# A change to a kernel

A Trainium2 kernel in Tile for eight cores. Each change is traced through the code before it is run; then its result is given, and at the end why.

## The inputs

From the reference program:

~~~python
kernel_name = 'mk_seq_postln_d1_jaxref_r8_6734e9'
~~~

The reference program's inputs, by name, type and shape, before any split over the cores:

~~~text
L0_attn_x: bfloat16 [8, 256, 128]
L0_attn_Wq: bfloat16 [128, 128]
L0_attn_bq: bfloat16 [128]
L0_attn_Wk: bfloat16 [128, 8]
L0_attn_bk: bfloat16 [8]
L0_attn_Wv: bfloat16 [128, 8]
L0_attn_bv: bfloat16 [8]
L0_attn_Wo: bfloat16 [128, 128]
L0_attn_bo: bfloat16 [128]
L0_ffn_g1: bfloat16 [128]
L0_ffn_g2: bfloat16 [128]
L0_ffn_wq: bfloat16 [128, 1024]
L0_ffn_wk: bfloat16 [128, 256]
L0_ffn_wv: bfloat16 [128, 256]
L0_ffn_wo: bfloat16 [1024, 128]
L0_ffn_router_w: bfloat16 [128, 8]
L0_ffn_router_b: bfloat16 [8]
L0_ffn_w1: bfloat16 [8, 128, 256]
L0_ffn_w2: bfloat16 [8, 128, 256]
L0_ffn_w3: bfloat16 [8, 256, 128]
~~~

## The kernel

This version passes the check below. Parts that the changes do not touch are left out, as marked.

~~~python
import numpy as np
import concourse.bass as bass
import concourse.tile as tile
from concourse import mybir
F32 = mybir.dt.float32
F32R = mybir.dt.float32r
BF = mybir.dt.bfloat16
U32 = mybir.dt.uint32
ALU = mybir.AluOpType
ACTF = mybir.ActivationFunctionType
AX = mybir.AxisListType
def input_shard_spec():
    return {"L0_attn_x": (("core_a", "core_b", "hbm"), None, None)}
def _tables():
    t = np.arange(256, dtype=np.float32)
    fr = (1.0 / 10000.0 ** (np.arange(0, 8, 2, dtype=np.float32) / np.float32(8))).astype(np.float32)
    ang = (t[:, None] * fr[None, :]).astype(np.float32)
    s1, c1 = np.sin(ang), np.cos(ang)
    C1 = np.concatenate([c1, -c1], 1).reshape(2, 128, 8).transpose(1, 0, 2).reshape(128, 16)
    S1 = np.concatenate([s1, s1], 1).reshape(2, 128, 8).transpose(1, 0, 2).reshape(128, 16)
    th = (10000.0 ** (-np.arange(0, 64, 2, dtype=np.float32) / 64)).astype(np.float32)
    tk = np.outer(t, th).astype(np.float32)
    c2, s2 = np.cos(tk).T, np.sin(tk).T
    C2 = np.concatenate([c2, c2, c2, c2], 0)
    S2 = np.concatenate([-s2, s2, -s2, s2], 0)
    iota = np.tile(np.arange(8, dtype=np.float32)[None], (128, 1))
    return np.ascontiguousarray(np.concatenate([C1, S1, iota], 1).astype(np.float32)), np.ascontiguousarray(
        np.concatenate([C2, S2], 1).astype(np.float32)
    )
def kernel(tc, ins, outs):
    nc = tc.nc
    out = outs[0]
    A = {k[8:]: v for k, v in ins.items() if k.startswith("L0_attn_")}
    Fi = {k[7:]: v for k, v in ins.items() if k.startswith("L0_ffn_")}
    smallc, ropec = _tables()
    smallc_d = nc.inline_tensor(smallc, name="smallc")
    ropec_d = nc.inline_tensor(ropec, name="ropec")
    rmask_d = nc.inline_tensor(np.tril(np.ones((8, 8), np.float32), -1), name="rmask")
    from contextlib import ExitStack
    PE, ACT, DVE, POOL = mybir.EngineType.PE, mybir.EngineType.Activation, mybir.EngineType.DVE, mybir.EngineType.Pool
    NV = 96
    with ExitStack() as es:
        cp = es.enter_context(tc.sbuf_pool(name="const", bufs=1))
        wk_ = es.enter_context(tc.sbuf_pool(name="work", bufs=1))
        ppool = es.enter_context(tc.sbuf_pool(name="pp", bufs=4))
        psS = es.enter_context(tc.psum_pool(name="psS", bufs=2))
        psm = es.enter_context(tc.psum_pool(name="psm", bufs=1))
        def bank(i, shape, dt=F32, name="sm"):
            return psm.tile(shape, dt, tag="b%d" % i, name="%s_b%d" % (name, i))
        es.enter_context(tc.manual_schedule(engines={PE, ACT, DVE, POOL}))
        warmt = cp.tile([128, 512], BF, name="warmt")
        nc.vector.memset(warmt[:], 0.0)
        wps = bank(3, [128, 512], name="warm")
        def warm(n, cols=512):
            for _ in range(n):
                nc.tensor.matmul(wps[:, 0:cols], lhsT=warmt[:, 0:128], rhs=warmt[:, 0:cols], start=True, stop=True)
        x_sb = cp.tile([128, 2, 128], BF, name="x_sb")
        nc.sync.dma_start(out=x_sb[:], in_=A["x"].rearrange("o (q p) c -> p (o q) c", p=128))
        wall = cp.tile([128, 144], BF, name="wall")
        ball = cp.tile([1, 144], BF, name="ball")
        nc.scalar.dma_start(out=wall[:, 0:128], in_=A["Wq"][:, :])
        nc.sync.dma_start(out=wall[:, 128:136], in_=A["Wk"][:, :])
        nc.scalar.dma_start(out=wall[:, 136:144], in_=A["Wv"][:, :])
        nc.gpsimd.dma_start(out=ball[:, 0:128], in_=A["bq"][:].unsqueeze(0))
        nc.gpsimd.dma_start(out=ball[:, 128:136], in_=A["bk"][:].unsqueeze(0))
        nc.gpsimd.dma_start(out=ball[:, 136:144], in_=A["bv"][:].unsqueeze(0))
        sc_sb = cp.tile([128, 40], F32, name="sc_sb")
        nc.sync.dma_start(out=sc_sb[:], in_=smallc_d[:, :])
        C1 = sc_sb[:, 0:16].rearrange("p (q d) -> p q d", q=2)
        S1 = sc_sb[:, 16:32].rearrange("p (q d) -> p q d", q=2)
        iota = sc_sb[:, 32:40]
        wo1 = cp.tile([128, 128], BF, name="wo1")
        nc.sync.dma_start(out=wo1[:], in_=A["Wo"][:, :])
        bob = cp.tile([128, 128], BF, name="bob")
        nc.sync.dma_start(out=bob[:], in_=A["bo"][:].partition_broadcast(128))
        g1 = cp.tile([128, 1], BF, name="g1")
        nc.sync.dma_start(out=g1[:], in_=Fi["g1"][:].unsqueeze(1))
        wk2 = cp.tile([128, 256], BF, name="wk2")
        nc.sync.dma_start(out=wk2[:], in_=Fi["wk"][:, :])
        wq2 = cp.tile([128, 1024], BF, name="wq2")
        nc.sync.dma_start(out=wq2[:], in_=Fi["wq"][:, :])
        tab2 = cp.tile([128, 2, 256], F32, name="tab2")
        nc.sync.dma_start(out=tab2[:], in_=ropec_d[:, :].rearrange("p (a t) -> p a t", a=2))
        wv2 = cp.tile([128, 256], BF, name="wv2")
        nc.sync.dma_start(out=wv2[:], in_=Fi["wv"][:, :])
        wo2 = cp.tile([128, 8, 128], BF, name="wo2")
        nc.sync.dma_start(out=wo2[:], in_=Fi["wo"].rearrange("(k p) d -> p k d", p=128))
        g2 = cp.tile([128, 1], BF, name="g2")
        nc.sync.dma_start(out=g2[:], in_=Fi["g2"][:].unsqueeze(1))
        g2b = cp.tile([128, 128], BF, name="g2b")
        nc.sync.dma_start(out=g2b[:], in_=Fi["g2"][:].partition_broadcast(128))
        rw_b = cp.tile([128, 8], BF, name="rw_b")
        nc.sync.dma_start(out=rw_b[:], in_=Fi["router_w"][:, :])
        rbb = cp.tile([128, 8], BF, name="rbb")
        nc.sync.dma_start(out=rbb[:], in_=Fi["router_b"][:].partition_broadcast(128))
        pid = nc.sync.partition_id()
        rmask = cp.tile([1, 8], F32, name="rmask_sb")
        nc.sync.dma_start(out=rmask[:], in_=rmask_d[bass.ds(pid, 1), :])
        w1 = cp.tile([128, 8, 256], BF, name="w1")
        nc.sync.dma_start(out=w1[:], in_=Fi["w1"].rearrange("e d h -> d e h"))
        w2 = cp.tile([128, 8, 256], BF, name="w2")
        nc.sync.dma_start(out=w2[:], in_=Fi["w2"].rearrange("e d h -> d e h"))
        w3 = cp.tile([128, 8, 2, 128], BF, name="w3")
        nc.sync.dma_start(out=w3[:], in_=Fi["w3"].rearrange("e (c p) d -> p e c d", p=128))
        idf = cp.tile([128, 128], F32, name="idf")
        idb = cp.tile([128, 128], BF, name="idb")
        onesb = cp.tile([128, 128], BF, name="onesb")
        nc.vector.memset(onesb[:], 1.0)
# ... lines 109 to 114 stand in the diff
        nc.gpsimd.affine_select(out=ustr[:], in_=onesb[:], pattern=[[1, 128]], compare_op=ALU.is_gt, fill=0.0, base=0, channel_multiplier=-1)
        vst = wk_.tile([128, 2, NV], F32R, name="vst")
        vf = wk_.tile([128, 2, 8], F32, name="vf")
        nc.vector.memset(vst[:, :, 18:NV].bitcast(F32), 0.0)
        nc.vector.memset(vst[:, :, 16:18].bitcast(F32), 1.0)
        warm(6)
        xT = wk_.tile([128, 2, 128], BF, name="xT")
        pt = bank(0, [128, 2, 128], BF)
        for q in range(2):
            nc.tensor.transpose(pt[:, q, :], x_sb[:, q, :], idb[:])
        nc.vector.tensor_copy(xT[:], pt[:])
        R = wk_.tile([128, 2, 17, 8], F32, name="R")
        Rb = wk_.tile([128, 2, 17, 8], F32, name="Rb")
        pq = bank(1, [128, 2, 144])
        for q in range(2):
            nc.tensor.matmul(pq[:, q, :], lhsT=xT[:, q, :], rhs=wall[:], start=True, stop=False)
            nc.tensor.matmul(pq[:, q, :], lhsT=onesb[0:1, :], rhs=ball[:], start=False, stop=True)
        warm(4)
        qk = pq[:, :, 0:136].rearrange("p q (h d) -> p q h d", d=8)
        nc.scalar.copy(vf[:], pq[:, :, 136:144])
        nc.vector.tensor_tensor(out=R[:], in0=qk, in1=C1.unsqueeze(2).to_broadcast([128, 2, 17, 8]), op=ALU.mult)
        for a in range(2):
            nc.vector.tensor_tensor(out=Rb[:, :, :, 4 * a : 4 * a + 4], in0=qk[:, :, :, 4 - 4 * a : 8 - 4 * a], in1=S1[:, :, 0:4].unsqueeze(2).to_broadcast([128, 2, 17, 4]), op=ALU.mult)
        nc.vector.tensor_add(R[:], R[:], Rb[:])
        Q32 = wk_.tile([128, 2, 16, 4, 8], BF, name="Q32")
        K32 = wk_.tile([128, 2, 4, 4, 8], BF, name="K32")
        rq = [R[:, q, 0:16, :].unsqueeze(2).to_broadcast([128, 16, 2, 8]) for q in range(2)]
        rk = R[:, :, 16, :].unsqueeze(2).to_broadcast([128, 2, 8, 8])
        kv = K32[:].rearrange("p q c (b a) d -> p q (c b) a d", a=2)
        for q in range(2):
            nc.scalar.copy(Q32[:, q, :, 0:2, :], rq[q])
        nc.vector.tensor_copy(kv[:, :, :, 0, :], rk)
        nc.vector.tensor_tensor(out=kv[:, :, :, 1, :], in0=rk, in1=kv[:, :, :, 0, :], op=ALU.subtract)
        QT = wk_.tile([128, 4, 2, 128], BF, name="QT")
        KT = wk_.tile([128, 2, 128], BF, name="KT")
        pk = bank(0, [128, 2, 128], BF)
        for q in range(2):
            nc.tensor.transpose(pk[:, q, :], K32[:, q].rearrange("p c a d -> p (c a d)"), idb[:])
        for q in range(2):
            nc.vector.tensor_tensor(out=Q32[:, q, :, 2:4, :], in0=rq[q], in1=Q32[:, q, :, 0:2, :], op=ALU.subtract)
        nc.scalar.copy(KT[:], pk[:])
        nc.vector.tensor_copy(vst[:, :, 0:8], vf[:])
        nc.vector.tensor_tensor(out=vst[:, :, 8:16], in0=vf[:], in1=vst[:, :, 0:8].bitcast(F32), op=ALU.subtract)
        pqt = bank(1, [128, 4, 2, 128], BF)
        for j in range(4):
            for q in range(2):
                nc.tensor.transpose(pqt[:, j, q, :], Q32[:, q, 4 * j : 4 * j + 4].rearrange("p h a d -> p (h a d)"), idb[:])
        nc.vector.tensor_copy(QT[:, 0:1], pqt[:, 0:1])
        nc.scalar.copy(QT[:, 1:2], pqt[:, 1:2])
        nc.vector.tensor_copy(QT[:, 2:3], pqt[:, 2:3])
        nc.vector.tensor_copy(QT[:, 3:4], pqt[:, 3:4])
        warm(2)
        wq2s = cp.tile([128, 1024], BF, name="wq2s")
        wk2s = cp.tile([128, 256], BF, name="wk2s")
        g1f = cp.tile([128, 1], F32, name="g1f")
        g2f = cp.tile([128, 1], F32, name="g2f")
        xb = wk_.tile([128, 2, 128], F32, name="xb")
        onesf = cp.tile([1, 128], F32, name="onesf")
        mhalf = cp.tile([128, 2, 1], F32, name="mhalf")
        v2h = wk_.tile([128, 2, 4, 66], F32R, name="v2h")
        nc.vector.memset(v2h[:, :, :, 64:66].bitcast(F32), 1.0)
        nc.vector.memset(mhalf[:], -0.5)
        nc.vector.memset(onesf[:], 1.0)
        def swap_copy(eng, dst, src, h, d):
            dv = dst.rearrange("p (h a d) -> p h a d", a=2, d=d)
# ... lines 180 to 362 stand in the diff
        hTh = wk_.tile([128, 2, 128], BF, name="hTh")
        hTl = wk_.tile([128, 2, 128], BF, name="hTl")
        nc.scalar.mul(hTh[:], phs[:], g2f[:])
        st2 = wk_.tile([128, 2, 6], F32, name="st2")
        mv2 = wk_.tile([128, 2, 2], F32, name="mv2")
        for q in range(2):
            nc.vector.bn_stats(st2[:, q, :], h2[:, q, :])
        for q in range(2):
            nc.vector.bn_aggr(mv2[:, q, :], st2[:, q, :])
        ms2 = wk_.tile([128, 2, 1], F32, name="ms2")
        nc.vector.tensor_tensor(out=ms2[:], in0=mv2[:, :, 0:1], in1=mv2[:, :, 0:1], op=ALU.mult)
        nc.vector.scalar_tensor_tensor(out=ms2[:], in0=ms2[:], scalar=1e-6, in1=mv2[:, :, 1:2], op0=ALU.add, op1=ALU.add)
        rsqrt(ms2[:], ms2[:])
        nc.vector.scalar_tensor_tensor(out=hTl[:], in0=phs[:], scalar=g2f[:], in1=hTh[:], op0=ALU.mult, op1=ALU.subtract)
        pl = bank(2, [128, 2, 8], name="pl")
        for q in range(2):
            nc.tensor.matmul(pl[:, q, :], lhsT=hTh[:, q, :], rhs=rw_b[:], start=True, stop=False)
            nc.tensor.matmul(pl[:, q, :], lhsT=hTl[:, q, :], rhs=rw_b[:], start=False, stop=True)
        lg = wk_.tile([128, 2, 8], F32, name="lg")
        for q in range(2):
            nc.vector.scalar_tensor_tensor(out=lg[:, q, :], in0=pl[:, q, :], scalar=ms2[:, q, :], in1=rbb[:], op0=ALU.mult, op1=ALU.add)
        xf = wk_.tile([128, 2, 128], F32, name="xf")
        xfc = wk_.tile([128, 2, 128], BF, name="xfc")
        for q in range(2):
            nc.scalar.mul(xfc[:, q], h2[:, q], ms2[:, q, :])
        top = wk_.tile([128, 2, 8], F32, name="top")
        idx = wk_.tile([128, 2, 8], U32, name="idx")
        for q in range(2):
            nc.vector.max(top[:, q, :], lg[:, q, :])
        for q in range(2):
            nc.vector.max_index(idx[:, q, :], top[:, q, :], lg[:, q, :])
        idxf = wk_.tile([128, 2, 2], F32, name="idxf")
        nc.vector.tensor_copy(idxf[:], idx[:, :, 0:2])
        oh = wk_.tile([128, 2, 2, 8], BF, name="oh")
        iob = iota.unsqueeze(1).unsqueeze(1).to_broadcast([128, 2, 2, 8])
        nc.vector.tensor_tensor(out=oh[:], in0=idxf[:].unsqueeze(3).to_broadcast([128, 2, 2, 8]), in1=iob, op=ALU.is_equal)
        pxf = bank(3, [128, 2, 128], BF, name="pxf")
        for q in range(2):
            nc.tensor.transpose(pxf[:, q, :], xfc[:, q, :], idb[:])
        xfb = wk_.tile([128, 256], BF, name="xfb")
        nc.scalar.mul(xfb[:], pxf[:].rearrange("p q t -> p (q t)"), g2f[:])
        pc = bank(2, [128, 3, 16], name="pc")
        ohf = [oh[:, q].rearrange("p k e -> p (k e)") for q in range(2)]
        nc.tensor.matmul(pc[:, 2, :], lhsT=onesb[:], rhs=ohf[0], start=True, stop=False)
        nc.tensor.matmul(pc[:, 2, :], lhsT=onesb[:], rhs=ohf[1], start=False, stop=True)
        cnt = wk_.tile([1, 16], F32, name="cnt")
        nc.vector.tensor_copy(cnt[:], pc[0:1, 2, :])
        pc2 = bank(0, [128, 2, 16], name="pc2")
        nc.tensor.matmul(pc2[:, 0, :], lhsT=utri[:], rhs=ohf[0], start=True, stop=False)
        nc.tensor.matmul(pc2[:, 0, :], lhsT=ustr[:], rhs=ohf[1], start=False, stop=True)
        nc.tensor.matmul(pc2[:, 1, :], lhsT=utri[:], rhs=ohf[0], start=True, stop=False)
        nc.tensor.matmul(pc2[:, 1, :], lhsT=utri[:], rhs=ohf[1], start=False, stop=True)
        every = wk_.tile([1, 8, 16], F32, name="every")
        with tc.collective(replica_groups=[list(range(8))], shared_outs=[every[:]], sems=1) as cc:
            cc.remote_dma_broadcast_einops(every[:], cnt[:], remote_sem=cc.sems[0], repeat="R p f -> S p R f")
            cc.wait_inc(cc.sems[0], 16, acquire=[every[:]])
        hb = wk_.tile([128, 8, 2, 256], BF, name="hb")
        ysb = wk_.tile([128, 8, 2, 128], BF, name="ysb")
        ubs = {}
        def uw(e):
            pu = psS.tile([128, 2, 512], F32, tag="S", name="U")
            for c in range(2):
                for n, w in enumerate((w1, w2)):
                    nc.tensor.matmul(pu[:, n, 256 * c : 256 * c + 256], lhsT=w[:, e, 128 * c : 128 * c + 128], rhs=xfb[:], start=True, stop=True)
            ub = ppool.tile([128, 512], F32, name="ub", tag="ub")
            nc.scalar.copy(ub[:], pu[:, 0, :])
            nc.vector.tensor_tensor(out=ub[:], in0=ub[:], in1=pu[:, 1, :], op=ALU.mult)
            ubs[e] = ub
        def gel(e):
            nc.scalar.activation(hb[:, e], ubs.pop(e)[:].rearrange("p (c t) -> p c t", c=2), ACTF.Gelu)
        def ym(e):
            yp = bank(1 + 2 * (e % 2), [128, 2, 128], name="yp")
            for q in range(2):
                for c in range(2):
                    nc.tensor.matmul(yp[:, q, :], lhsT=hb[:, e, c, 128 * q : 128 * q + 128], rhs=w3[:, e, c, :], start=(c == 0), stop=(c == 1))
            (nc.vector.tensor_copy if e % 2 else nc.scalar.copy)(ysb[:, e], yp[:])
        loc = wk_.tile([128, 2, 2, 8], F32, name="loc")
        d01 = wk_.tile([128, 2, 1], F32, name="d01")
        sc = wk_.tile([128, 2, 2], F32, name="sc")
        e01 = wk_.tile([128, 2, 1], F32, name="e01")
        acc = wk_.tile([128, 2, 128], F32, name="acc")
        nc.vector.tensor_tensor(out=d01[:], in0=top[:, :, 1:2], in1=top[:, :, 0:1], op=ALU.subtract)
        nc.scalar.activation(e01[:], d01[:], ACTF.Exp)
        uw(0)
        nc.vector.tensor_copy(loc[:], pc2[:].rearrange("p q (k e) -> p q k e", k=2))
        nc.vector.tensor_tensor(out=loc[:, :, 1, :], in0=loc[:, :, 0, :], in1=loc[:, :, 1, :], op=ALU.add)
        nc.vector.tensor_scalar(out=d01[:], in0=e01[:], scalar1=1.0, scalar2=None, op0=ALU.add)
        nc.vector.reciprocal(sc[:, :, 0:1], d01[:])
        nc.vector.tensor_tensor(out=sc[:, :, 1:2], in0=sc[:, :, 0:1], in1=e01[:], op=ALU.mult)
        gel(0)
        uw(1)
        for q in range(2):
            nc.gpsimd.tensor_tensor(out=acc[:, q], in0=x1p[:, q], in1=h2[:, q], op=ALU.add)
# ... lines 456 to 462 left out
        nc.vector.tensor_tensor(out=evm[:], in0=every[:], in1=rmask[:].unsqueeze(2).to_broadcast([1, 8, 16]), op=ALU.mult)
        pre = wk_.tile([1, 2, 8], F32, name="pre")
        nc.vector.reduce_sum(pre[:].rearrange("p k e -> p (k e)"), evm[:].rearrange("p r f -> p f r"), axis=AX.X)
        nc.vector.tensor_tensor(out=pre[:, 1, :], in0=pre[:, 0, :], in1=pre[:, 1, :], op=ALU.add)
        pp = bank(2, [128, 16], name="ppre")
# ... lines 468 to 472 left out
        nc.vector.tensor_tensor(out=pos[:], in0=loc[:].rearrange("p q k e -> p q (k e)"), in1=pp[:].unsqueeze(1).to_broadcast([128, 2, 16]), op=ALU.add)
        em = wk_.tile([128, 2, 2, 8], F32, name="em")
        nc.vector.scalar_tensor_tensor(out=em[:].rearrange("p q k e -> p (q k e)"), in0=pos[:].rearrange("p q f -> p (q f)"), scalar=256.0, in1=oh[:].rearrange("p q k e -> p (q k e)"), op0=ALU.is_lt, op1=ALU.mult)
        emi = wk_.tile([128, 2, 2, 8], F32, name="emi")
        nc.vector.tensor_tensor(out=emi[:], in0=em[:], in1=iob, op=ALU.mult)
        tm = wk_.tile([128, 2, 2], F32, name="tm")
        asg = wk_.tile([128, 2, 2], F32, name="asg")
        nc.vector.reduce_sum(tm[:], em[:], axis=AX.X)
        nc.vector.reduce_sum(asg[:], emi[:], axis=AX.X)
        nc.vector.tensor_tensor(out=tm[:], in0=tm[:], in1=sc[:], op=ALU.mult)
# ... lines 483 to 485 left out
        nc.vector.tensor_tensor(out=wy[:], in0=tm[:, :, 0:1], in1=tm[:, :, 1:2], op=ALU.add)
# ... lines 487 to 490 left out
        for q in range(2):
            nc.vector.tensor_scalar(out=coef[:, q, :], in0=iota, scalar1=mm[:, q, :], scalar2=wy[:, q, :], op0=ALU.is_equal, op1=ALU.mult)
        wx = wk_.tile([128, 2, 1], F32, name="wx")
        nc.vector.tensor_tensor(out=wx[:], in0=sc[:, :, 0:1], in1=sc[:, :, 1:2], op=ALU.add)
        nc.vector.tensor_tensor(out=wx[:], in0=wx[:], in1=wy[:], op=ALU.subtract)
        dg = wk_.tile([128, 2, 8, 128], BF, name="dg")
        idb8 = idb[:].unsqueeze(1).to_broadcast([128, 8, 128])
        nc.gpsimd.tensor_tensor(out=dg[:, 1], in0=idb8, in1=coef[:, 1, :].unsqueeze(2).to_broadcast([128, 8, 128]), op=ALU.mult)
# ... lines 499 to 501 left out
        for q in range(2):
            nc.vector.scalar_tensor_tensor(out=xf[:, q], in0=h2[:, q], scalar=ms2[:, q, :], in1=g2b[:], op0=ALU.mult, op1=ALU.mult)
            nc.vector.scalar_tensor_tensor(out=acc[:, q], in0=xf[:, q], scalar=wx[:, q, :], in1=acc[:, q], op0=ALU.mult, op1=ALU.add)
# ... lines 505 to 507 left out
        nc.vector.tensor_tensor(out=dg[:, 0], in0=idb8, in1=coef[:, 0, :].unsqueeze(2).to_broadcast([128, 8, 128]), op=ALU.mult)
        gel(7)
        ym(6)
        yc = [bank(0, [128, 128], name="yc0"), bank(2, [128, 128], name="yc1")]
# ... lines 512 to 522 left out
        for q in range(2):
            nc.vector.tensor_tensor(out=acc[:, q], in0=acc[:, q], in1=yc[q][:], op=ALU.add)
        for q in range(2):
            nc.vector.bn_stats(st3[:, q, :], acc[:, q, :])
        for q in range(2):
            nc.vector.bn_aggr(mv3[:, q, :], st3[:, q, :])
        nc.vector.tensor_scalar(out=rs3[:], in0=mv3[:, :, 1:2], scalar1=1e-5, scalar2=None, op0=ALU.add)
        rsqrt(rs3[:], rs3[:])
        for q in range(2):
            nc.vector.tensor_scalar(out=fin[:, q], in0=acc[:, q], scalar1=mv3[:, q, 0:1], scalar2=rs3[:, q, :], op0=ALU.subtract, op1=ALU.mult)
        full = wk_.tile([128, 8, 256], BF, name="full")
        finv = fin[:].rearrange("p q d -> p (q d)")
        with tc.collective(replica_groups=[list(range(8))], shared_outs=[full[:]], sems=1) as cc:
            cc.remote_dma_broadcast_einops(full[:], finv, remote_sem=cc.sems[0], repeat="R p f -> S p R f")
            cc.wait_inc(cc.sems[0], 16, acquire=[full[:]])
        nc.sync.dma_start(out=out.rearrange("r (p two) d -> p r (two d)", two=2), in_=full[:])
~~~

## The check

Each version is built for the chip and then run in the instruction-level simulator with its race detector on. The run must end, and the outputs must be finite and agree with the reference within bounds. A version can fail by a data race, a semaphore race, a deadlock, NaN or inf, wrong values, a read of memory that it has not written, or a refusal by the build. The simulator fills memory that was never written with NaN and refuses most reads of bytes that still belong to an earlier tile. Tile gives a tile its slot at its first write; tiles of one tag take their slots in the order in which the code first writes them, while other ready work may be reordered; a deadlock over slots is found when the kernel is built.

## Change 1, to the kernel above

~~~diff
--- before.py
+++ after.py
@@ -109,6 +109,8 @@
         nc.vector.memset(idf[:], 0.0)
         nc.gpsimd.affine_select(out=idb[:], in_=idf[:], pattern=[[-1, 128]], compare_op=ALU.not_equal, fill=1.0, base=0, channel_multiplier=1)
         nc.gpsimd.affine_select(out=idf[:], in_=idf[:], pattern=[[-1, 128]], compare_op=ALU.not_equal, fill=1.0, base=0, channel_multiplier=1)
+        onescol = cp.tile([128, 1], F32, name="onescol")
+        nc.vector.memset(onescol[:], 1.0)
         utri = cp.tile([128, 128], BF, name="utri")
         ustr = cp.tile([128, 128], BF, name="ustr")
         nc.gpsimd.affine_select(out=utri[:], in_=onesb[:], pattern=[[1, 128]], compare_op=ALU.is_ge, fill=0.0, base=0, channel_multiplier=-1)
@@ -180,183 +182,236 @@
             sv = src.rearrange("p (h a d) -> p h a d", a=2, d=d)
             eng.tensor_copy(dv[:, :, 0, :], sv[:, :, 1, :])
             eng.tensor_copy(dv[:, :, 1, :], sv[:, :, 0, :])
-        o1 = wk_.tile([128, 2, 16, 8], F32, name="o1")
-        o1w = wk_.tile([128, 2, 16, 16], F32, name="o1w")
-        po = [bank(2, [128, 512]), bank(0, [128, 512])]
-        def score_chunk(ps, lhs, rhs):
-            for kb, lo, hi in ((0, 0, 256), (1, 256, 384)):
-                for i in range(2):
-                    nc.tensor.matmul(ps[:, i, lo:hi], lhsT=lhs(i, kb), rhs=rhs(i, kb), start=True, stop=True)
-        def exp_mask(ps, scale):
-            P = ppool.tile([128, 2, 384], F32R, name="P", tag="P")
-            nc.scalar.activation(P[:], ps[:, :, 0:384], ACTF.Exp, scale=scale)
-            for b in (0, 256):
-                pv = P[:, :, b : b + 128]
-                nc.gpsimd.affine_select(out=pv, in_=pv.bitcast(F32), pattern=[[0, 2], [1, 128]], compare_op=ALU.is_ge, fill=0.0, base=0, channel_multiplier=-1)
-            return P
-        Ps = {}
-        for s in range(8 + 2):
-            if s >= 2:
-                P = Ps.pop(s - 2)
-                for i in range(2):
-                    h = 2 * (s - 2) + i
-                    o_ = slice(18 * h, 18 * h + NV)
-                    nc.tensor.matmul(po[0][:, o_], lhsT=P[:, i, 0:128], rhs=vst[:, 0, :], start=True, stop=True)
-                    nc.tensor.matmul(po[1][:, o_], lhsT=P[:, i, 128:256], rhs=vst[:, 0, :], start=True, stop=False)
-                    nc.tensor.matmul(po[1][:, o_], lhsT=P[:, i, 256:384], rhs=vst[:, 1, :], start=False, stop=True)
-            if s < 8:
-                ps = psS.tile([128, 2, 512], F32, tag="S", name="S")
-                def lhs(i, kb, s=s):
-                    r = 32 * ((2 * s + i) % 4)
-                    return KT[r : r + 32, kb, :]
-                def rhs(i, kb, s=s):
-                    h = 2 * s + i
-                    r = 32 * (h % 4)
-                    return QT[r : r + 32, h // 4, kb:2, :].rearrange("p q t -> p (q t)")
-                score_chunk(ps, lhs, rhs)
-                Ps[s] = exp_mask(ps, float(1.0 / np.sqrt(8.0)))
-            if s == 2:
-                nc.vector.tensor_copy(g1f[:], g1[:])
-                nc.vector.tensor_copy(g2f[:], g2[:])
-                nc.vector.tensor_tensor(out=xb[:], in0=x_sb[:], in1=bob[:].unsqueeze(1).to_broadcast([128, 2, 128]), op=ALU.add)
-                swap_copy(nc.vector, wk2s[:], wk2[:], 4, 32)
-                swap_copy(nc.vector, wq2s[:], wq2[:], 16, 32)
-        warm(4)
-        rec1 = wk_.tile([128, 2, 16, 1], F32, name="rec1")
-        for q in range(2):
-            pv = po[q][:, 0:288].rearrange("p (h d) -> p h d", d=18)
-            nc.vector.reciprocal(rec1[:, q], pv[:, :, 16:17])
-            nc.vector.tensor_tensor(out=o1w[:, q], in0=pv[:, :, 0:16], in1=rec1[:, q].to_broadcast([128, 16, 16]), op=ALU.mult)
-            nc.vector.tensor_tensor(out=o1[:, q], in0=o1w[:, q, :, 0:8], in1=o1w[:, q, :, 8:16], op=ALU.add)
-        o1h = wk_.tile([128, 2, 128], BF, name="o1h")
-        o1l = wk_.tile([128, 2, 128], BF, name="o1l")
-        h1 = wk_.tile([128, 2, 128], F32, name="h1")
-        pots = [bank(1, [128, 128]), bank(2, [128, 128])]
-        pas = bank(0, [128, 2, 128])
-        for q in range(2):
-            nc.tensor.transpose(pots[q][:], o1[:, q].rearrange("p h d -> p (h d)"), idf[:])
-            nc.scalar.copy(o1h[:, q], pots[q][:])
-            nc.vector.tensor_tensor(out=o1l[:, q], in0=pots[q][:], in1=o1h[:, q], op=ALU.subtract)
-        for q in range(2):
-            nc.tensor.matmul(pas[:, q, :], lhsT=o1h[:, q, :], rhs=wo1[:], start=True, stop=False)
-            nc.tensor.matmul(pas[:, q, :], lhsT=o1l[:, q, :], rhs=wo1[:], start=False, stop=True)
-        warm(6)
         def rsqrt(dst, src):
             nc.gpsimd.tensor_tensor(out=dst, in0=src, in1=mhalf[:], op=ALU.pow)
-        st1 = wk_.tile([128, 2, 6], F32, name="st1")
-        mv1 = wk_.tile([128, 2, 2], F32, name="mv1")
-        nc.vector.tensor_tensor(out=h1[:], in0=pas[:], in1=xb[:], op=ALU.add)
-        for q in range(2):
-            nc.vector.bn_stats(st1[:, q, :], h1[:, q, :])
-        for q in range(2):
-            nc.vector.bn_aggr(mv1[:, q, :], st1[:, q, :])
-        rs1 = wk_.tile([128, 2, 1], F32, name="rs1")
-        ms1 = wk_.tile([128, 2, 1], F32, name="ms1")
-        nc.vector.tensor_scalar(out=ms1[:], in0=mv1[:, :, 1:2], scalar1=1.0 + 1e-6, scalar2=1e-11, op0=ALU.mult, op1=ALU.add)
-        nc.vector.tensor_scalar(out=rs1[:], in0=mv1[:, :, 1:2], scalar1=1e-5, scalar2=None, op0=ALU.add)
-        rsqrt(ms1[:], ms1[:])
-        rsqrt(rs1[:], rs1[:])
-        x1 = wk_.tile([128, 2, 128], F32, name="x1")
-        x1p = wk_.tile([128, 2, 128], F32, name="x1p")
-        xn = wk_.tile([128, 2, 128], F32, name="xn")
-        xnh = wk_.tile([128, 2, 128], BF, name="xnh")
-        xnl = wk_.tile([128, 2, 128], BF, name="xnl")
-        for q in range(2):
-            nc.vector.tensor_scalar(out=xn[:, q], in0=h1[:, q], scalar1=mv1[:, q, 0:1], scalar2=ms1[:, q, :], op0=ALU.subtract, op1=ALU.mult)
-        pxs = [bank(1, [128, 128]), bank(2, [128, 128])]
-        for q in range(2):
-            nc.tensor.transpose(pxs[q][:], xn[:, q, :], idf[:])
-            nc.scalar.mul(xnh[:, q], pxs[q][:], g1f[:])
-            nc.vector.scalar_tensor_tensor(out=xnl[:, q], in0=pxs[q][:], scalar=g1f[:], in1=xnh[:, q], op0=ALU.mult, op1=ALU.subtract)
-        warm(2)
-        xh = xnh[:].rearrange("p q t -> p (q t)")
-        xl = xnl[:].rearrange("p q t -> p (q t)")
-        v2l = wk_.tile([128, 2, 4, 64], BF, name="v2l")
-        v2f = wk_.tile([128, 2, 4, 64], F32, name="v2f")
-        pab = [None]
-        def proj(wp, wsw):
-            pr = bank(0, [128, 2, 256])
-            for a, w in enumerate((wp, wsw)):
-                nc.tensor.matmul(pr[:, a, :], lhsT=w, rhs=xh, start=True, stop=False)
-                nc.tensor.matmul(pr[:, a, :], lhsT=w, rhs=xl, start=False, stop=True)
-            return pr
-        def rope2(pr, dst):
-            ab = ppool.tile([128, 2, 256], F32, name="ab", tag="ab")
-            nc.vector.tensor_tensor(out=ab[:], in0=pr[:], in1=tab2[:], op=ALU.mult)
-            nc.vector.tensor_tensor(out=dst, in0=ab[:, 0, :], in1=ab[:, 1, :], op=ALU.add)
-        def wcols(w, c):
-            return w[:, 128 * c : 128 * c + 128]
-        k2T = wk_.tile([128, 2, 256], F32, name="k2T")
-        q2T = wk_.tile([128, 8, 256], F32, name="q2T")
-        o2 = wk_.tile([128, 2, 16, 64], F32, name="o2")
-        rec2 = wk_.tile([128, 2, 16, 1], F32, name="rec2")
-        oTh = wk_.tile([128, 8, 256], BF, name="oTh")
-        oTl = wk_.tile([128, 8, 256], BF, name="oTl")
-        rope2(proj(wcols(wk2, 0), wcols(wk2s, 0)), k2T[:, 0, :])
-        pv = bank(2, [128, 2, 256])
-        for q in range(2):
-            nc.tensor.matmul(pv[:, q, :], lhsT=xnh[:, q, :], rhs=wv2[:], start=True, stop=False)
-            nc.tensor.matmul(pv[:, q, :], lhsT=xnl[:, q, :], rhs=wv2[:], start=False, stop=True)
-        pvv = pv[:].rearrange("p q (h d) -> p q h d", h=4)
-        nc.scalar.copy(v2h[:, :, :, 0:64], pvv)
-        rope2(proj(wcols(wq2, 0), wcols(wq2s, 0)), q2T[:, 0, :])
-        rope2(proj(wcols(wk2, 1), wcols(wk2s, 1)), k2T[:, 1, :])
-        nc.vector.tensor_tensor(out=v2l[:], in0=pvv, in1=v2h[:, :, :, 0:64].bitcast(F32), op=ALU.subtract)
-        for q in range(2):
-            nc.vector.tensor_scalar(out=x1[:, q], in0=h1[:, q], scalar1=mv1[:, q, 0:1], scalar2=rs1[:, q, :], op0=ALU.subtract, op1=ALU.mult)
-        for q in range(2):
-            for b in range(2):
-                nc.sync.dma_start(out=x1p[64 * q : 64 * q + 64, b, :], in_=x1[b::2, q, :])
-        pacc = bank(3, [128, 2, 128], name="pacc")
-        po2s = {}
-        for s in range(1, 8 + 4):
-            if s < 8:
-                rope2(proj(wcols(wq2, s), wcols(wq2s, s)), q2T[:, s, :])
-            c = s - 1
-            if 0 <= c < 8:
+        tiles = {}
+        def T(shape, dt, name):
+            if name not in tiles:
+                tiles[name] = wk_.tile(shape, dt, name=name)
+            return tiles[name]
+        def attention(safe):
+            o1 = T([128, 2, 16, 8], F32, name="o1")
+            o1w = T([128, 2, 16, 16], F32, name="o1w")
+            po = [bank(2, [128, 512]), bank(0, [128, 512])]
+            def score_chunk(ps, lhs, rhs):
+                for kb, lo, hi in ((0, 0, 256), (1, 256, 384)):
+                    for i in range(2):
+                        nc.tensor.matmul(ps[:, i, lo:hi], lhsT=lhs(i, kb), rhs=rhs(i, kb), start=True, stop=True)
+            def exp_mask(ps, scale):
+                P = ppool.tile([128, 2, 384], F32R, name="P", tag="P")
+                nc.scalar.activation(P[:], ps[:, :, 0:384], ACTF.Exp, scale=scale)
+                for b in (0, 256):
+                    pv = P[:, :, b : b + 128]
+                    nc.gpsimd.affine_select(out=pv, in_=pv.bitcast(F32), pattern=[[0, 2], [1, 128]], compare_op=ALU.is_ge, fill=0.0, base=0, channel_multiplier=-1)
+                return P
+            def exp_true_max(lhs, rhs, scale):
                 ps = psS.tile([128, 2, 512], F32, tag="S", name="S")
-                def lhs(i, kb, c=c):
-                    return k2T[64 * i : 64 * i + 64, c % 2, 128 * kb : 128 * kb + 128]
-                def rhs(i, kb, c=c):
-                    return q2T[64 * i : 64 * i + 64, c, 128 * kb : 256]
+                for qb, kb, lo in ((0, 0, 0), (1, 0, 128), (1, 1, 256)):
+                    for i in range(2):
+                        nc.tensor.matmul(ps[:, i, lo : lo + 128], lhsT=rhs(i, 0)[:, 128 * qb : 128 * qb + 128], rhs=lhs(i, kb), start=True, stop=True)
+                X = T([128, 2, 384], F32, name="Xs")
+                nc.scalar.copy(X[:], ps[:, :, 0:384])
+                for b in (0, 256):
+                    xv = X[:, :, b : b + 128]
+                    nc.gpsimd.affine_select(out=xv, in_=xv, pattern=[[0, 2], [-1, 128]], compare_op=ALU.is_ge, fill=-3e38, base=0, channel_multiplier=1)
+                nm = T([128, 2, 2], F32, name="nm")
+                rng = (slice(0, 128), slice(128, 384))
+                for qb in range(2):
+                    nc.vector.reduce_max(nm[:, :, qb : qb + 1], X[:, :, rng[qb]], axis=AX.X)
+                nc.vector.tensor_scalar(out=nm[:], in0=nm[:], scalar1=-scale, scalar2=None, op0=ALU.mult)
+                for i in range(2):
+                    for qb in range(2):
+                        nc.scalar.activation(X[:, i, rng[qb]], X[:, i, rng[qb]], ACTF.Exp, scale=scale, bias=nm[:, i, qb : qb + 1])
+                pt_ = psS.tile([128, 2, 512], F32, tag="S", name="S")
+                for i in range(2):
+                    for b in (0, 128, 256):
+                        nc.tensor.transpose(pt_[:, i, b : b + 128], X[:, i, b : b + 128], idf[:])
+                P = ppool.tile([128, 2, 384], F32R, name="P", tag="P")
+                nc.vector.tensor_copy(P[:], pt_[:, :, 0:384])
+                return P
+            def probs(lhs, rhs, scale):
+                if safe:
+                    return exp_true_max(lhs, rhs, scale)
+                ps = psS.tile([128, 2, 512], F32, tag="S", name="S")
                 score_chunk(ps, lhs, rhs)
-                Ps[c] = exp_mask(ps, 0.125)
-            c = s - 2
-            if 0 <= c < 8:
-                P = Ps.pop(c)
-                Pb = P[:].bitcast(BF).rearrange("p i (t two) -> p i t two", two=2)
-                po2 = bank(1, [128, 2, 2, 66])
-                for i in range(2):
-                    kvh = (2 * c + i) % 4
-                    for q, blks in ((0, ((0, 0),)), (1, ((128, 0), (256, 1)))):
-                        for n, (b, kb) in enumerate(blks):
-                            nc.tensor.matmul(po2[:, q, i, :], lhsT=P[:, i, b : b + 128], rhs=v2h[:, kb, kvh, :], start=(n == 0), stop=False)
-                        for n, (b, kb) in enumerate(blks):
-                            nc.tensor.matmul(po2[:, q, i, 0:64], lhsT=Pb[:, i, b : b + 128, 1], rhs=v2l[:, kb, kvh, :], start=False, stop=(n == len(blks) - 1))
-                rec = rec2[:, :, 2 * c : 2 * c + 2, :]
-                nc.vector.reciprocal(rec, po2[:, :, :, 64:65])
-                nc.vector.tensor_tensor(out=o2[:, :, 2 * c : 2 * c + 2, :], in0=po2[:, :, :, 0:64], in1=rec.to_broadcast([128, 2, 2, 64]), op=ALU.mult)
-            c = s - 3
-            if 0 <= c < 8:
-                pt2 = bank(2, [128, 2, 128])
-                for q in range(2):
-                    nc.tensor.transpose(pt2[:, q, :], o2[:, q, 2 * c : 2 * c + 2, :].rearrange("p h d -> p (h d)"), idf[:])
-                pf = pt2[:].rearrange("p q t -> p (q t)")
-                nc.scalar.copy(oTh[:, c], pf)
-                nc.vector.tensor_tensor(out=oTl[:, c], in0=pf, in1=oTh[:, c], op=ALU.subtract)
-            c = s - 4
-            if 0 <= c < 8:
-                for j in range(2):
-                    for n, src in enumerate((oTh, oTl)):
-                        w = src[:, c].rearrange("p (t two) -> p two t", two=2)[:, j, :]
-                        nc.tensor.matmul(pacc[:, j, :], lhsT=w, rhs=wo2[:, c, :], start=(c == 0 and j == 0 and n == 0), stop=(c == 7 and n == 1), skip_group_check=True)
-        warm2 = bank(1, [128, 512], name="warm2")
-        def warmb(n):
-            for _ in range(n):
-                nc.tensor.matmul(warm2[:], lhsT=warmt[:, 0:128], rhs=warmt[:], start=True, stop=True)
-        warmb(2)
-        h2 = wk_.tile([128, 2, 128], F32, name="h2")
-        nc.vector.tensor_tensor(out=h2[:], in0=pacc[:], in1=x1p[:], op=ALU.add)
+                return exp_mask(ps, scale)
+            Ps = {}
+            for s in range(8 + 2):
+                if s >= 2:
+                    P = Ps.pop(s - 2)
+                    for i in range(2):
+                        h = 2 * (s - 2) + i
+                        o_ = slice(18 * h, 18 * h + NV)
+                        nc.tensor.matmul(po[0][:, o_], lhsT=P[:, i, 0:128], rhs=vst[:, 0, :], start=True, stop=True)
+                        nc.tensor.matmul(po[1][:, o_], lhsT=P[:, i, 128:256], rhs=vst[:, 0, :], start=True, stop=False)
+                        nc.tensor.matmul(po[1][:, o_], lhsT=P[:, i, 256:384], rhs=vst[:, 1, :], start=False, stop=True)
+                if s < 8:
+                    def lhs(i, kb, s=s):
+                        r = 32 * ((2 * s + i) % 4)
+                        return KT[r : r + 32, kb, :]
+                    def rhs(i, kb, s=s):
+                        h = 2 * s + i
+                        r = 32 * (h % 4)
+                        return QT[r : r + 32, h // 4, kb:2, :].rearrange("p q t -> p (q t)")
+                    Ps[s] = probs(lhs, rhs, float(1.0 / np.sqrt(8.0)))
+                if s == 2 and not safe:
+                    nc.vector.tensor_copy(g1f[:], g1[:])
+                    nc.vector.tensor_copy(g2f[:], g2[:])
+                    nc.vector.tensor_tensor(out=xb[:], in0=x_sb[:], in1=bob[:].unsqueeze(1).to_broadcast([128, 2, 128]), op=ALU.add)
+                    swap_copy(nc.vector, wk2s[:], wk2[:], 4, 32)
+                    swap_copy(nc.vector, wq2s[:], wq2[:], 16, 32)
+            if not safe:
+                warm(4)
+            rec1 = T([128, 2, 16, 1], F32, name="rec1")
+            for q in range(2):
+                pv = po[q][:, 0:288].rearrange("p (h d) -> p h d", d=18)
+                nc.vector.reciprocal(rec1[:, q], pv[:, :, 16:17])
+                nc.vector.tensor_tensor(out=o1w[:, q], in0=pv[:, :, 0:16], in1=rec1[:, q].to_broadcast([128, 16, 16]), op=ALU.mult)
+                nc.vector.tensor_tensor(out=o1[:, q], in0=o1w[:, q, :, 0:8], in1=o1w[:, q, :, 8:16], op=ALU.add)
+            o1h = T([128, 2, 128], BF, name="o1h")
+            o1l = T([128, 2, 128], BF, name="o1l")
+            h1 = T([128, 2, 128], F32, name="h1")
+            pots = [bank(1, [128, 128]), bank(2, [128, 128])]
+            pas = bank(0, [128, 2, 128])
+            for q in range(2):
+                nc.tensor.transpose(pots[q][:], o1[:, q].rearrange("p h d -> p (h d)"), idf[:])
+                nc.scalar.copy(o1h[:, q], pots[q][:])
+                nc.vector.tensor_tensor(out=o1l[:, q], in0=pots[q][:], in1=o1h[:, q], op=ALU.subtract)
+            for q in range(2):
+                nc.tensor.matmul(pas[:, q, :], lhsT=o1h[:, q, :], rhs=wo1[:], start=True, stop=False)
+                nc.tensor.matmul(pas[:, q, :], lhsT=o1l[:, q, :], rhs=wo1[:], start=False, stop=True)
+            if not safe:
+                warm(6)
+            st1 = T([128, 2, 6], F32, name="st1")
+            mv1 = T([128, 2, 2], F32, name="mv1")
+            nc.vector.tensor_tensor(out=h1[:], in0=pas[:], in1=xb[:], op=ALU.add)
+            for q in range(2):
+                nc.vector.bn_stats(st1[:, q, :], h1[:, q, :])
+            for q in range(2):
+                nc.vector.bn_aggr(mv1[:, q, :], st1[:, q, :])
+            rs1 = T([128, 2, 1], F32, name="rs1")
+            ms1 = T([128, 2, 1], F32, name="ms1")
+            nc.vector.tensor_scalar(out=ms1[:], in0=mv1[:, :, 1:2], scalar1=1.0 + 1e-6, scalar2=1e-11, op0=ALU.mult, op1=ALU.add)
+            nc.vector.tensor_scalar(out=rs1[:], in0=mv1[:, :, 1:2], scalar1=1e-5, scalar2=None, op0=ALU.add)
+            rsqrt(ms1[:], ms1[:])
+            rsqrt(rs1[:], rs1[:])
+            x1 = T([128, 2, 128], F32, name="x1")
+            x1p = T([128, 2, 128], F32, name="x1p")
+            xn = T([128, 2, 128], F32, name="xn")
+            xnh = T([128, 2, 128], BF, name="xnh")
+            xnl = T([128, 2, 128], BF, name="xnl")
+            for q in range(2):
+                nc.vector.tensor_scalar(out=xn[:, q], in0=h1[:, q], scalar1=mv1[:, q, 0:1], scalar2=ms1[:, q, :], op0=ALU.subtract, op1=ALU.mult)
+            pxs = [bank(1, [128, 128]), bank(2, [128, 128])]
+            for q in range(2):
+                nc.tensor.transpose(pxs[q][:], xn[:, q, :], idf[:])
+                nc.scalar.mul(xnh[:, q], pxs[q][:], g1f[:])
+                nc.vector.scalar_tensor_tensor(out=xnl[:, q], in0=pxs[q][:], scalar=g1f[:], in1=xnh[:, q], op0=ALU.mult, op1=ALU.subtract)
+            if not safe:
+                warm(2)
+            xh = xnh[:].rearrange("p q t -> p (q t)")
+            xl = xnl[:].rearrange("p q t -> p (q t)")
+            v2l = T([128, 2, 4, 64], BF, name="v2l")
+            v2f = T([128, 2, 4, 64], F32, name="v2f")
+            pab = [None]
+            def proj(wp, wsw):
+                pr = bank(0, [128, 2, 256])
+                for a, w in enumerate((wp, wsw)):
+                    nc.tensor.matmul(pr[:, a, :], lhsT=w, rhs=xh, start=True, stop=False)
+                    nc.tensor.matmul(pr[:, a, :], lhsT=w, rhs=xl, start=False, stop=True)
+                return pr
+            def rope2(pr, dst):
+                ab = ppool.tile([128, 2, 256], F32, name="ab", tag="ab")
+                nc.vector.tensor_tensor(out=ab[:], in0=pr[:], in1=tab2[:], op=ALU.mult)
+                nc.vector.tensor_tensor(out=dst, in0=ab[:, 0, :], in1=ab[:, 1, :], op=ALU.add)
+            def wcols(w, c):
+                return w[:, 128 * c : 128 * c + 128]
+            k2T = T([128, 2, 256], F32, name="k2T")
+            q2T = T([128, 8, 256], F32, name="q2T")
+            o2 = T([128, 2, 16, 64], F32, name="o2")
+            rec2 = T([128, 2, 16, 1], F32, name="rec2")
+            oTh = T([128, 8, 256], BF, name="oTh")
+            oTl = T([128, 8, 256], BF, name="oTl")
+            rope2(proj(wcols(wk2, 0), wcols(wk2s, 0)), k2T[:, 0, :])
+            pv = bank(2, [128, 2, 256])
+            for q in range(2):
+                nc.tensor.matmul(pv[:, q, :], lhsT=xnh[:, q, :], rhs=wv2[:], start=True, stop=False)
+                nc.tensor.matmul(pv[:, q, :], lhsT=xnl[:, q, :], rhs=wv2[:], start=False, stop=True)
+            pvv = pv[:].rearrange("p q (h d) -> p q h d", h=4)
+            nc.scalar.copy(v2h[:, :, :, 0:64], pvv)
+            rope2(proj(wcols(wq2, 0), wcols(wq2s, 0)), q2T[:, 0, :])
+            rope2(proj(wcols(wk2, 1), wcols(wk2s, 1)), k2T[:, 1, :])
+            nc.vector.tensor_tensor(out=v2l[:], in0=pvv, in1=v2h[:, :, :, 0:64].bitcast(F32), op=ALU.subtract)
+            for q in range(2):
+                nc.vector.tensor_scalar(out=x1[:, q], in0=h1[:, q], scalar1=mv1[:, q, 0:1], scalar2=rs1[:, q, :], op0=ALU.subtract, op1=ALU.mult)
+            for q in range(2):
+                for b in range(2):
+                    nc.sync.dma_start(out=x1p[64 * q : 64 * q + 64, b, :], in_=x1[b::2, q, :])
+            pacc = bank(3, [128, 2, 128], name="pacc")
+            po2s = {}
+            for s in range(1, 8 + 4):
+                if s < 8:
+                    rope2(proj(wcols(wq2, s), wcols(wq2s, s)), q2T[:, s, :])
+                c = s - 1
+                if 0 <= c < 8:
+                    def lhs(i, kb, c=c):
+                        return k2T[64 * i : 64 * i + 64, c % 2, 128 * kb : 128 * kb + 128]
+                    def rhs(i, kb, c=c):
+                        return q2T[64 * i : 64 * i + 64, c, 128 * kb : 256]
+                    Ps[c] = probs(lhs, rhs, 0.125)
+                c = s - 2
+                if 0 <= c < 8:
+                    P = Ps.pop(c)
+                    Pb = P[:].bitcast(BF).rearrange("p i (t two) -> p i t two", two=2)
+                    po2 = bank(1, [128, 2, 2, 66])
+                    for i in range(2):
+                        kvh = (2 * c + i) % 4
+                        for q, blks in ((0, ((0, 0),)), (1, ((128, 0), (256, 1)))):
+                            for n, (b, kb) in enumerate(blks):
+                                nc.tensor.matmul(po2[:, q, i, :], lhsT=P[:, i, b : b + 128], rhs=v2h[:, kb, kvh, :], start=(n == 0), stop=False)
+                            for n, (b, kb) in enumerate(blks):
+                                nc.tensor.matmul(po2[:, q, i, 0:64], lhsT=Pb[:, i, b : b + 128, 1], rhs=v2l[:, kb, kvh, :], start=False, stop=(n == len(blks) - 1))
+                    rec = rec2[:, :, 2 * c : 2 * c + 2, :]
+                    nc.vector.reciprocal(rec, po2[:, :, :, 64:65])
+                    nc.vector.tensor_tensor(out=o2[:, :, 2 * c : 2 * c + 2, :], in0=po2[:, :, :, 0:64], in1=rec.to_broadcast([128, 2, 2, 64]), op=ALU.mult)
+                c = s - 3
+                if 0 <= c < 8:
+                    pt2 = bank(2, [128, 2, 128])
+                    for q in range(2):
+                        nc.tensor.transpose(pt2[:, q, :], o2[:, q, 2 * c : 2 * c + 2, :].rearrange("p h d -> p (h d)"), idf[:])
+                    pf = pt2[:].rearrange("p q t -> p (q t)")
+                    nc.scalar.copy(oTh[:, c], pf)
+                    nc.vector.tensor_tensor(out=oTl[:, c], in0=pf, in1=oTh[:, c], op=ALU.subtract)
+                c = s - 4
+                if 0 <= c < 8:
+                    for j in range(2):
+                        for n, src in enumerate((oTh, oTl)):
+                            w = src[:, c].rearrange("p (t two) -> p two t", two=2)[:, j, :]
+                            nc.tensor.matmul(pacc[:, j, :], lhsT=w, rhs=wo2[:, c, :], start=(c == 0 and j == 0 and n == 0), stop=(c == 7 and n == 1), skip_group_check=True)
+            warm2 = bank(1, [128, 512], name="warm2")
+            def warmb(n):
+                for _ in range(n):
+                    nc.tensor.matmul(warm2[:], lhsT=warmt[:, 0:128], rhs=warmt[:], start=True, stop=True)
+            if not safe:
+                warmb(2)
+            h2 = T([128, 2, 128], F32, name="h2")
+            nc.vector.tensor_tensor(out=h2[:], in0=pacc[:], in1=x1p[:], op=ALU.add)
+            return h2, x1p, rec1, rec2
+        h2, x1p, rec1, rec2 = attention(False)
+        sf = wk_.tile([128, 2, 32], F32, name="sf")
+        sfs = wk_.tile([128, 1], F32, name="sfs")
+        for n, r in enumerate((rec1, rec2)):
+            rv = r[:].rearrange("p q h o -> p (q h o)")
+            nc.vector.tensor_scalar(out=sf[:, n], in0=rv, scalar1=1e-30, scalar2=None, op0=ALU.is_gt)
+            nc.vector.scalar_tensor_tensor(out=sf[:, n], in0=rv, scalar=1e25, in1=sf[:, n], op0=ALU.is_lt, op1=ALU.mult)
+        nc.vector.reduce_sum(sfs[:], sf[:].rearrange("p a b -> p (a b)"), axis=AX.X)
+        pfl = bank(2, [1, 1], name="pfl")
+        nc.tensor.matmul(pfl[:], lhsT=sfs[:], rhs=onescol[:], start=True, stop=True)
+        flag = wk_.tile([1, 1], mybir.dt.int32, name="flag")
+        nc.vector.tensor_scalar(out=flag[:], in0=pfl[:], scalar1=8192.0, scalar2=None, op0=ALU.is_lt)
+        fv = nc.values_load(flag[0:1, 0:1], min_val=0, max_val=1)
+        with tc.If(fv == 1):
+            attention(True)
         phs = bank(0, [128, 2, 128], name="phs")
         for q in range(2):
             nc.tensor.transpose(phs[:, q, :], h2[:, q, :], idf[:])
~~~

### Trace

1. The diff in order.
 - Hunk 1 adds `onescol`, [128,1] F32 in pool `const`, filled by a DVE memset.
 - Hunk 2 moves `rsqrt` up and adds the tile cache `T`.
 - It wraps both attentions and the first `h2` in `attention(safe)`, and adds `exp_true_max` (tiles `Xs` and `nm`, tags "S" and "P").
 - After the first call it adds `sf`, `sfs`, `pfl` (tag b2), `flag`, `values_load`, and `tc.If(fv == 1)` around `attention(True)`.

2. `onescol`: the memset covers [128,1], and its first reader is the `pfl` matmul, much later. Its DVE neighbours are the `idf` and utri/ustr setup, which do not touch it. It closes at the memset.

3. Does `attention(False)` still issue the old stream? `probs` takes `ps = psS.tile(...)`, then `score_chunk`, then `exp_mask`.
 - At s=0 the "S" tile is written by 4 matmuls and P by the Exp, as before. At s=2 P(0) is popped, head 0 goes to po columns 0:96 and head 1 to 18:114, then ps(2) is written and the block under `s == 2 and not safe` runs. At s=9 only P(7) is consumed, and head 15 covers 270:366.
 - In the second loop s=1 writes q2T chunk 1 and Ps[0]; s=5 does projection 5, scores 4, values 3, transpose 2 and output 1; s=11 does output chunk 7 only.
 - Every `warm` call runs when `not safe` holds. The order is the old one.

4. Do any names go missing now that they are local? The printed tail uses `h2`, `x1p`, `rsqrt`, `g2f`, `ms2` and `iota`. `attention` returns `h2` and `x1p`, `rsqrt` stands outside it, and g2f is made before it. `warmb`, `xh` and `pv` become local and no printed later line reads them. Some tail lines are left out, so nothing is claimed of those.

5. Does `T` make all work tiles share one slot? `wk_` has bufs=1, and `tiles[name] = wk_.tile(shape, dt, name=name)` gives each its own explicit name, as the direct calls did. The cache gives the second call the same object, so there is no second allocation that would wait for a live `h2` or `x1p`. `v2f` is never written and so takes no slot.

6. The flag arithmetic. `rec1` and `rec2` are [128,2,16,1], and each flattens to 32 columns, filling sf[:,0] and sf[:,1].
 - The loops write rec1 for q=0,1 over 16 heads, and rec2 for c=0..7 in pairs `2*c:2*c+2`, so all 32 columns are written in each.
 - Each `sf` element is 1 if 1e-30 < rec < 1e25. `sfs` sums 64 columns. The matmul contracts 128 partitions into [1,1], so the healthy total is 64*128 = 8192, exact in fp32.
 - `is_lt` 8192 then gives 0. An inf or NaN reciprocal fails a comparison and gives 1. With every reciprocal between 1e-30 and 1e25, the branch is not taken.

7. Operands here: `sfs` and `onescol` are both F32 in SBUF and the output is F32 in PSUM. The flag instruction is DVE with one PSUM input and an int32 output in SBUF. The Trainium skill's PSUM page allows a VectorE read of PSUM, with at most one tensor input from there, which this meets. `pfl` in b2 follows the last `pt2`, whose readers are the oTh copy and the oTl subtraction; Tile carries that release into the first write of `pfl`.

8. PSUM capacity: "S" is [128,2,512] F32, 4 KiB, two banks, times bufs=2, so 4 banks; b0 to b3 are 4 more. That makes 8 of 8, unchanged, since `pfl` reuses b2. The new SBUF is Xs 3072 B plus a few small tiles, so a space sum is skipped.

9. The safe path's shapes. For (qb,kb,lo) = (0,0,0), (1,0,128), (1,1,256), lhsT is the 128-column query slice of `rhs(i, 0)`, 256 wide, and rhs is the key block. ps rows are queries and columns are keys.
 - Select keeps p - t >= 0, so keys at or before the query stay. `rng` 0:128 and 128:384 match query blocks 0 and 1.
 - Each [128,128] block is transposed back to keys by queries at the columns `exp_mask` uses. All 384 columns of X are written before the transposes, and DVE copies them to F32R P. The layout agrees.
 - i=0 and i=1 use different row tiles but go to ps[:,0] and ps[:,1], separate banks, so the PSUM page's row-tile warning is met.

10. Slots in the safe path: "S" is taken by ps, then pt_, twice per step. ps is released after `nc.scalar.copy(X[:], ...)`, which pt_ does not depend on except through X. With two buffers the next ps waits only on the earlier ps, and the next pt_ on the copy to P. At most two P tiles wait, out of 4. No cycle arises. `Xs` and `nm` have bufs=1 but are one tile each, and rewriting waits on the transposes and activations by tracked dependencies.

11. `warm2 = bank(1, ...)` is called in the safe path but never written there. Does it hold b1 against `yp`? A slot is given at first write, so it holds nothing. `wps` in b3 is not written in the safe path either, since `warm` is guarded, so it does not return after `pacc`.

12. The conditional itself. `flag` is written before `values_load` reads it, a dependency through the tile. The block schedules as a discrete unit, so nothing from `phs` on mixes into it. `phs` reads `h2` from whichever writer ran last. The x1p DMAs inside also write x1p, and the later GpSimd read depends on both. Whether the manual schedule accepts a branch with a Sync DMA in it is not shown by any printed line.

13. Does the safe path reread anything released? QT, KT, vst, wk2s, wq2s, xb and tab2 are single named tiles with no later sharer under their tags, and the ones in v2h columns 64:66 persist because only 0:64 is rewritten.

14. Weighing: no certain fault was met. The riskiest new access is the register load of `flag` steering the branch around rewritten `h2` and `x1p`, closed by the tracked write of `flag` and by the discrete block. The remaining doubt is a refusal by the build or a semaphore complaint around the branch. The forecast is a pass with the branch not taken.

Verdict before the run: it passes the check (chance of passing: 69 in 100).

### Result

The version passed the check.

## Why change 1 passed

A near version deadlocked:

~~~text
concourse.bass_interp.DeadlockException: Deadlock detected!
Tile pacc_b3_489 (needed by I-613, InstMatmult from kernel.py::387) is waiting for a slot of tag 'b3' of pool 'psm' (bufs=1); all of that tag's slots are held by warm_b3_113.
If the tiles on a line above must be live at the same time, raise bufs= for their tag or give some of them another tag.
Core 0, ins I-614, InstMatmult from kernel.py::387 deadlocked waiting for instruction I-613, InstMatmult from kernel.py::387 to start in instruction I-614
Core 0, ins I-615, InstMatmult from kernel.py::387 deadlocked waiting for instruction I-614, InstMatmult from kernel.py::387 to start in instruction I-615
[cut]
~~~

From that version to this one:

~~~diff
--- before.py
+++ after.py
@@ -261,5 +261,6 @@
                     swap_copy(nc.vector, wk2s[:], wk2[:], 4, 32)
                     swap_copy(nc.vector, wq2s[:], wq2[:], 16, 32)
-            warm(4)
+            if not safe:
+                warm(4)
             rec1 = T([128, 2, 16, 1], F32, name="rec1")
             for q in range(2):
@@ -280,5 +281,6 @@
                 nc.tensor.matmul(pas[:, q, :], lhsT=o1h[:, q, :], rhs=wo1[:], start=True, stop=False)
                 nc.tensor.matmul(pas[:, q, :], lhsT=o1l[:, q, :], rhs=wo1[:], start=False, stop=True)
-            warm(6)
+            if not safe:
+                warm(6)
             st1 = T([128, 2, 6], F32, name="st1")
             mv1 = T([128, 2, 2], F32, name="mv1")
@@ -306,5 +308,6 @@
                 nc.scalar.mul(xnh[:, q], pxs[q][:], g1f[:])
                 nc.vector.scalar_tensor_tensor(out=xnl[:, q], in0=pxs[q][:], scalar=g1f[:], in1=xnh[:, q], op0=ALU.mult, op1=ALU.subtract)
-            warm(2)
+            if not safe:
+                warm(2)
             xh = xnh[:].rearrange("p q t -> p (q t)")
             xl = xnl[:].rearrange("p q t -> p (q t)")
@@ -390,5 +393,6 @@
                 for _ in range(n):
                     nc.tensor.matmul(warm2[:], lhsT=warmt[:, 0:128], rhs=warmt[:], start=True, stop=True)
-            warmb(2)
+            if not safe:
+                warmb(2)
             h2 = T([128, 2, 128], F32, name="h2")
             nc.vector.tensor_tensor(out=h2[:], in0=pacc[:], in1=x1p[:], op=ALU.add)
~~~

The place nearest to breaking is tag `b3` of `psm`, which has bufs=1 and serves both `wps = bank(3, ...)` and `pacc = bank(3, ...)`. `wps` is one tile made outside `attention`, so its slot is released only after its last accessor anywhere in the code.

In the near version `warm(4)`, `warm(6)` and `warm(2)` also ran in `attention(True)`. The last write of `wps` then stood behind the first call's `pacc` matmuls on PE, an engine listed in `manual_schedule`. `pacc` needed the slot, the slot needed the later warm matmuls, and those stood behind `pacc`. The message names this: `pacc_b3_489`, needed by I-613, waits while the slot is "held by warm_b3_113". It does not say which call I-613 belongs to; the first is likely, since its `pacc` comes before the second call's warm matmuls.

With `if not safe:` before those three calls, the last `wps` write is `warm(2)` of the first call, ahead of `pacc`. The slot rule comes from the message and Tile's release behaviour. The guard on `warmb(2)` does not bear on it: `warm2` is a fresh `b1` tile in each call. In the original kernel the single pass through the code put every warm call before `pacc`.

On a chip. No chip run of this version is shown, and a pass in the simulator leaves that open.

The trace in hindsight. The forecast was right. Step 11 decided it: `wps` "is not written in the safe path either, since `warm` is guarded, so it does not return after `pacc`". That is the very condition whose absence deadlocked the near version, though step 14 names the `flag` load as the riskiest access instead.

Step 2 is false in "Its DVE neighbours are the `idf` and utri/ustr setup": `utri` and `ustr` are filled by `nc.gpsimd.affine_select`, and the next printed DVE writes are the `vst` memsets.

Step 4 left the omitted tail lines open and step 12 the branch under the manual schedule; the pass settles both for build and simulator. Whether the arm was ever taken, and its values, are not shown.

To carry over. When a block is made callable twice, check each bufs=1 tile created outside it: if the second call still accesses that tile, its slot stays held past the first call's next tile of the same tag, and the build can deadlock.
